# A change to a kernel

A Trainium2 kernel in Tile. Each change is traced through the code before it is run; then its result is given, and at the end why.

## The inputs

From the reference program:

~~~python
kernel_name = 'mk_adj_preln_d2_adj_512_f85b59'
def setup_inputs(seed: int = 0):
    np.random.seed(seed)
    _w = jnp.asarray
    def _rec_inputs():
        import jax
        import jax.numpy as jnp
        _gk = jax.random.key(seed)
        x = -0.0003929 + 0.9999 * jax.random.normal(jax.random.fold_in(_gk, 1), (128, 128, 512), jnp.float32)
        _w = (1.0 + jnp.arange(128, dtype=jnp.float32)) ** -0.5
        _w = _w / _w.mean()
        _pij = jnp.clip(0.0625 * _w[:, None] * _w[None, :], 0.0, 1.0)
        _a = jax.random.uniform(jax.random.fold_in(_gk, 2), (128, 128)) < _pij
        _a = jnp.logical_or(_a, jnp.swapaxes(_a, -1, -2))
        _a = jnp.logical_or(_a, jnp.eye(128, dtype=bool))
        _af = _a.astype(jnp.float32)
        _af = _af * jax.random.uniform(jax.random.fold_in(_gk, 3), (128, 128), jnp.float32, 0.05, 1)
        adj = _af
        return x, adj
    x, adj = _rec_inputs()
    def _L0_gnn_setup():
        import jax, jax.numpy as jnp
        import numpy as np
        B, N, F_IN, F_OUT = (16, 2048, 512, 512)
        key = jax.random.key(seed)
        k1, k2, k3 = jax.random.split(key, 3)
        x = jax.random.normal(k1, (B, N, F_IN), dtype=jnp.float32)
        adj = jax.random.uniform(k2, (N, N), dtype=jnp.float32)
        bound = np.sqrt(6.0 / F_OUT)
        weight = jax.random.uniform(k3, (F_IN, F_OUT), dtype=jnp.float32, minval=-bound, maxval=bound)
        bias = jnp.zeros((F_OUT,), dtype=jnp.float32)
        return {'x': x, 'adj': adj, 'weight': weight, 'bias': bias}
    _L0_gnn_all = _L0_gnn_setup()
    _L0_gnn_in = {k: v for k, v in _L0_gnn_all.items() if k in ('weight', 'bias', )}
    del _L0_gnn_all
    def _L1_gnn_setup():
        import jax, jax.numpy as jnp
        import numpy as np
        B, N, D, H = (4, 2048, 512, 8)
        HD = D // H
        key = jax.random.key(seed)
        ks = jax.random.split(key, 10)
        x = jax.random.normal(ks[0], (B, N, D), dtype=jnp.float32)
        adj = (jax.random.uniform(ks[1], (N, N)) < 0.1).astype(jnp.float32)
        s = 1.0 / np.sqrt(D)
        Wq = jax.random.normal(ks[2], (D, D), dtype=jnp.float32) * s
        Wk = jax.random.normal(ks[3], (D, D), dtype=jnp.float32) * s
        Wv = jax.random.normal(ks[4], (D, D), dtype=jnp.float32) * s
        Wo = jax.random.normal(ks[5], (D, D), dtype=jnp.float32) * s
        bq = jnp.zeros((D,), jnp.float32)
        bk = jnp.zeros((D,), jnp.float32)
        bv = jnp.zeros((D,), jnp.float32)
        bo = jnp.zeros((D,), jnp.float32)
        return {'x': x, 'adj': adj, 'Wq': Wq, 'bq': bq, 'Wk': Wk, 'bk': bk, 'Wv': Wv, 'bv': bv, 'Wo': Wo, 'bo': bo}
    _L1_gnn_all = _L1_gnn_setup()
    _L1_gnn_in = {k: v for k, v in _L1_gnn_all.items() if k in ('Wq', 'bq', 'Wk', 'bk', 'Wv', 'bv', 'Wo', 'bo', )}
    del _L1_gnn_all
    return {
        "x": x,
        "adj": adj,
        "L0_gnn_weight": _L0_gnn_in["weight"],
        "L0_gnn_bias": _L0_gnn_in["bias"],
        "L1_gnn_Wq": _L1_gnn_in["Wq"],
        "L1_gnn_bq": _L1_gnn_in["bq"],
        "L1_gnn_Wk": _L1_gnn_in["Wk"],
        "L1_gnn_bk": _L1_gnn_in["bk"],
        "L1_gnn_Wv": _L1_gnn_in["Wv"],
        "L1_gnn_bv": _L1_gnn_in["bv"],
        "L1_gnn_Wo": _L1_gnn_in["Wo"],
        "L1_gnn_bo": _L1_gnn_in["bo"],
    }
~~~

## The kernel

This version passes the check below.

~~~python
from contextlib import ExitStack
import concourse.bass as bass
import concourse.tile as tile
from concourse import mybir
from concourse.masks import make_identity
from concourse._compat import with_exitstack
F32 = mybir.dt.float32
AF = mybir.ActivationFunctionType
ALU = mybir.AluOpType
AX = mybir.AxisListType
EPS = 1e-5
NEG = 1e9
A11, A12, S1, A22, S2, S3, S4 = range(7)
W11, W21, W22, T1, T2, T3, T4 = range(7)
PRODUCTS = ((A11, W11), (A12, W21), (S1, T1), (S2, T2), (A22, T4), (S3, T3), (S4, W22))
@with_exitstack
def kernel_body(
    ctx: ExitStack,
    tc: tile.TileContext,
    x: bass.AP,
    adj: bass.AP,
    w0: bass.AP,
    b0: bass.AP,
    wq: bass.AP,
    bq: bass.AP,
    wk: bass.AP,
    bk: bass.AP,
    wv: bass.AP,
    bv: bass.AP,
    wo: bass.AP,
    bo: bass.AP,
    out: bass.AP,
):
    nc = tc.nc
    B, N, D = x.shape
    P = 128
    H = 8
    HD = D // H
    NC = D // P
    GB = 4
    NG = B // GB
    SCALE = HD ** -0.5
    const = ctx.enter_context(tc.tile_pool(name="const", bufs=1))
    xp = ctx.enter_context(tc.tile_pool(name="xp", bufs=8))
    hp = ctx.enter_context(tc.tile_pool(name="hp", bufs=3))
    op = ctx.enter_context(tc.tile_pool(name="op", bufs=1))
    qp = ctx.enter_context(tc.tile_pool(name="qp", bufs=1))
    ap = ctx.enter_context(tc.tile_pool(name="ap", bufs=3))
    tp = ctx.enter_context(tc.tile_pool(name="tp", bufs=2))
    sp = ctx.enter_context(tc.tile_pool(name="sp", bufs=6))
    ps_c = ctx.enter_context(tc.tile_pool(name="ps_c", bufs=4, space=bass.MemoryType.PSUM))
    ps_t = ctx.enter_context(tc.tile_pool(name="ps_t", bufs=2, space=bass.MemoryType.PSUM))
    ps_s = ctx.enter_context(tc.tile_pool(name="ps_s", bufs=1, space=bass.MemoryType.PSUM))
    def small_bank(name):
        return ps_t.tile([P, 512], F32, tag="bank", name=name)
    adj_sb = const.tile([P, N], F32, name="adj_sb")
    nc.sync.dma_start(adj_sb, adj)
    xts = {}
    def load_x(g):
        for half in range(2):
            t = xp.tile([P, 2, D], F32, tag="xt", name=f"xt_{g}_{half}")
            b = g * GB + 2 * half
            nc.sync.dma_start(t, x[b : b + 2].rearrange("b n f -> n b f"))
            xts[g, half] = t
    load_x(0)
    w_sb = {}
    w12 = {}
    def load_w(name, w):
        t = const.tile([P, 7, 2, 256], F32, name=f"w_{name}")
        u = hp.tile([P, 2, 256], F32, tag="h", name=f"w12_{name}")
        q = w.rearrange("(k c p) (o f) -> k o p c f", p=P, c=2, f=256)
        nc.scalar.dma_start(t[:, W11], q[0, 0])
        nc.scalar.dma_start(u, q[0, 1])
        nc.scalar.dma_start(t[:, W22], q[1, 1])
        nc.scalar.dma_start(t[:, W21], q[1, 0])
        w_sb[name], w12[name] = t, u
    def combine_w(name):
        t, u = w_sb[name], w12[name]
        nc.vector.tensor_tensor(t[:, T1], u, t[:, W11], ALU.subtract)
        nc.vector.tensor_tensor(t[:, T2], t[:, W22], t[:, T1], ALU.subtract)
        nc.vector.tensor_tensor(t[:, T3], t[:, W22], u, ALU.subtract)
        nc.vector.tensor_tensor(t[:, T4], t[:, W21], t[:, T2], ALU.subtract)
    def load_b(name, b):
        t = const.tile([P, D], F32, name=f"b_{name}")
        nc.scalar.dma_start(t, b.partition_broadcast(P))
        return t
    load_w("0", w0)
    b0_bc = load_b("0", b0)
    ident = const.tile([P, P], F32, name="ident")
    make_identity(nc, ident)
    mhalf = const.tile([P, 2], F32, name="mhalf")
    nc.vector.memset(mhalf, -0.5)
    deg = const.tile([P, 1], F32, name="deg")
    nc.vector.tensor_reduce(deg, adj_sb, AX.X, ALU.add)
    pos = const.tile([P, 1], F32, name="pos")
    nc.vector.tensor_scalar(pos, deg, 0.0, None, ALU.is_gt)
    degc = const.tile([P, 1], F32, name="degc")
    nc.vector.tensor_scalar(degc, deg, 1.1754944e-38, None, ALU.max)
    dis = const.tile([P, 1], F32, name="dis")
    nc.gpsimd.tensor_tensor(dis, degc, mhalf[:, 0:1], ALU.pow)
    disz = const.tile([P, 1], F32, name="disz")
    nc.vector.tensor_tensor(disz, dis, pos, ALU.mult)
    an = const.tile([P, N], F32, name="an")
    nc.vector.tensor_scalar(an, adj_sb, disz, None, ALU.mult)
    pt_an = small_bank("pt_an")
    nc.tensor.transpose(pt_an[:, :N], an, ident)
    ant = const.tile([P, N], F32, name="ant")
    nc.vector.tensor_scalar(ant, pt_an[:, :N], disz, None, ALU.mult)
    msk = const.tile([P, N], F32, name="msk")
    nc.vector.tensor_scalar(msk, adj_sb, 1.0, NEG, ALU.subtract, ALU.mult)
    combine_w("0")
    def norm_scale_shift(src, name):
        st = sp.tile([P, 2, 6], F32, tag="st", name=f"st_{name}")
        mv = sp.tile([P, 2, 2], F32, tag="mv", name=f"mv_{name}")
        for j in range(2):
            nc.vector.bn_stats(st[:, j, :], src[:, j, :])
            nc.vector.bn_aggr(mv[:, j, :], st[:, j, :])
        ve = sp.tile([P, 2], F32, tag="ve", name=f"ve_{name}")
        nc.vector.tensor_scalar(ve, mv[:, :, 1], EPS, None, ALU.add)
        rs = sp.tile([P, 2], F32, tag="rs", name=f"rs_{name}")
        nc.gpsimd.tensor_tensor(rs, ve, mhalf, ALU.pow)
        nb = sp.tile([P, 2], F32, tag="nb", name=f"nb_{name}")
        nc.vector.scalar_tensor_tensor(nb, mv[:, :, 0], -1.0, rs, ALU.mult, ALU.mult)
        return rs, nb
    def normalised(src, j, scale_shift, name):
        rs, nb = scale_shift
        h = hp.tile([P, D], F32, tag="h", name=name)
        nc.scalar.activation(h, src[:, j, :], AF.Relu, bias=nb[:, j : j + 1], scale=rs[:, j : j + 1])
        return h
    def add_bias(t, bias):
        nc.gpsimd.tensor_tensor(t, t, bias.unsqueeze(1).to_broadcast([P, 2, D]), ALU.add)
    def operands(name):
        return op.tile([P, 7, 2, 2, P], F32, tag=f"op_{name[0]}", name=f"op_{name}")
    def blocks_of(t, b):
        half, j = divmod(b, 2)
        return t[:, 2 * half : 2 * half + 2, :, j, :]
    def combine_a(t):
        nc.vector.tensor_tensor(t[:, S3], t[:, A11], t[:, S1], ALU.subtract)
        nc.vector.tensor_tensor(t[:, S1], t[:, S1], t[:, A22], ALU.add)
        nc.vector.tensor_tensor(t[:, S2], t[:, S1], t[:, A11], ALU.subtract)
        nc.vector.tensor_tensor(t[:, S4], t[:, A12], t[:, S2], ALU.subtract)
    def products(bank, a, w, n, first, weights_stay):
        i, k = PRODUCTS[n]
        for c in range(2):
            for r in range(2):
                if weights_stay:
                    lhsT, rhs = w[:, k, c, r * P : (r + 1) * P], a[:, i, c].rearrange("p j n -> p (j n)")
                else:
                    lhsT, rhs = a[:, i, c, r, :], w[:, k, c, :]
                nc.tensor.matmul(
                    bank[:, r, :],
                    lhsT,
                    rhs,
                    start=first and c == 0 and r == 0,
                    stop=True,
                    skip_group_check=True,
                )
    def projection(name, a, w, first_read, second_read, weights_stay):
        banks = {}
        def step(n):
            def bank(key):
                if key not in banks:
                    banks[key] = ps_c.tile([P, 2, 256], F32, tag="chain", name=f"c{key}_{name}")
                return banks[key]
            key = "abdacad"[n]
            fresh = key not in banks
            t = bank(key)
            products(t, a(), w_sb[w], n, fresh, weights_stay)
            if n == 0:
                first_read((0, 0), t)
            elif n == 1:
                second_read((0, 0), t)
            elif n == 2:
                first_read((1, 1), t)
            elif n == 3:
                first_read((0, 1), t)
            elif n == 4:
                first_read((1, 0), t)
            elif n == 5:
                second_read((1, 0), t)
                second_read((1, 1), t)
            else:
                second_read((0, 1), t)
        return [lambda n=n: step(n) for n in range(7)]
    scale1, op_a, op_h, op_o = {}, {}, {}, {}
    def ln1(g, half):
        scale1[g, half] = norm_scale_shift(xts[g, half], f"1_{g}_{half}")
    def gcn_mix(g, b):
        half, j = divmod(b, 2)
        if b == 0:
            op_a[g] = operands(f"a_{g}")
        h = normalised(xts[g, half], j, scale1[g, half], f"h_{g}_{b}")
        pa = small_bank(f"pa_{g}_{b}")
        for c in range(NC):
            nc.tensor.matmul(pa[:, c * P : (c + 1) * P], h[:, c * P : (c + 1) * P], ant, start=True, stop=True)
        nc.vector.tensor_copy(blocks_of(op_a[g], b), pa.rearrange("p (y c n) -> p y c n", y=2, c=2))
        if j == 1:
            add_bias(xts[g, half], b0_bc)
        if b == GB - 1:
            combine_a(op_a[g])
    def residual_reads(g):
        def read(block, bank):
            half, y = block
            t = xts[g, half][:, :, y * 256 : (y + 1) * 256]
            nc.vector.tensor_tensor(t, bank, t, ALU.add)
        return read
    def gcn_weight(g):
        read = residual_reads(g)
        return projection(f"w_{g}", lambda: op_a[g], "0", read, read, False)
    h2s = {}
    def ln2(g, half):
        t = xts[g, half]
        s = norm_scale_shift(t, f"2_{g}_{half}")
        h2s[g, half] = s
    def transpose_h(g, b):
        half, j = divmod(b, 2)
        if b == 0:
            op_h[g] = operands(f"h_{g}")
        h2 = normalised(xts[g, half], j, h2s[g, half], f"h2_{g}_{b}")
        pt = small_bank(f"pt_{g}_{b}")
        for c in range(NC):
            nc.tensor.transpose(pt[:, c * P : (c + 1) * P], h2[:, c * P : (c + 1) * P], ident)
        nc.scalar.copy(blocks_of(op_h[g], b), pt.rearrange("p (y c n) -> p y c n", y=2, c=2))
        if j == 1:
            add_bias(xts[g, half], bo_bc)
        if b == GB - 1:
            combine_a(op_h[g])
    qs, ks, vs = {}, {}, {}
    def qk(g, i):
        nm, store = (("q", qs), ("k", ks))[i]
        def region(block):
            half, y = block
            return store[g][:, 2 * y : 2 * y + 2, half * 256 : (half + 1) * 256]
        def first_read(block, bank):
            if g not in store:
                store[g] = qp.tile([P, NC, GB * P], F32, tag=nm, name=f"{nm}_{g}")
            dst = region(block)
            for r in range(2):
                oc = 2 * block[1] + r
                nc.scalar.activation(
                    dst[:, r, :], bank[:, r, :], AF.Identity, bias=bqk[:, i, oc : oc + 1], scale=1.0
                )
        def second_read(block, bank):
            dst = region(block)
            nc.vector.tensor_tensor(dst, bank, dst, ALU.add)
        return projection(f"{nm}_{g}", lambda: op_h[g], nm, first_read, second_read, True)
    def values(g):
        def region(block):
            half, y = block
            return vs[g][:, 2 * half : 2 * half + 2, y * 256 : (y + 1) * 256]
        def first_read(block, bank):
            if g not in vs:
                vs[g] = qp.tile([P, GB, D], F32, tag="v", name=f"v_{g}")
            nc.scalar.copy(region(block), bank)
        def second_read(block, bank):
            dst = region(block)
            nc.vector.tensor_tensor(dst, bank, dst, ALU.add)
        return projection(f"v_{g}", lambda: op_h[g], "v", first_read, second_read, False)
    atts, aTs = {}, {}
    def scores(g, b):
        cols = slice(b * P, (b + 1) * P)
        pss = ps_s.tile([P, 2, NC, P], F32, tag="pss", name=f"pss_{g}_{b}")
        for c in range(NC):
            for p in range(2):
                rows = slice(p * HD, (p + 1) * HD)
                nc.tensor.matmul(pss[:, p, c, :], qs[g][rows, c, cols], ks[g][rows, c, cols], start=True, stop=True)
        att = ap.tile([P, H, P], F32, tag="att", name=f"att_{g}_{b}")
        nc.vector.scalar_tensor_tensor(
            att,
            pss.rearrange("q p c k -> q (p c) k"),
            SCALE,
            msk.unsqueeze(1).to_broadcast([P, H, P]),
            ALU.mult,
            ALU.add,
        )
        nmx = sp.tile([P, H], F32, tag="nmx", name=f"nmx_{g}_{b}")
        nc.vector.tensor_reduce(nmx, att, AX.X, ALU.max, negate=True)
        sm = sp.tile([P, H], F32, tag="sm", name=f"sm_{g}_{b}")
        for h in range(H):
            nc.scalar.activation(
                att[:, h, :], att[:, h, :], AF.Exp, bias=nmx[:, h : h + 1], scale=1.0, accum_out=sm[:, h : h + 1]
            )
        rsm = sp.tile([P, H], F32, tag="rsm", name=f"rsm_{g}_{b}")
        nc.vector.reciprocal(rsm, sm)
        nc.gpsimd.tensor_tensor(att, att, rsm.unsqueeze(2).to_broadcast([P, H, P]), ALU.mult)
        atts[g, b] = att
    def transpose_att(g, b):
        att = atts.pop((g, b))
        aT = tp.tile([P, H, P], F32, tag="aT", name=f"aT_{g}_{b}")
        for p in range(2):
            pt = small_bank(f"paT_{g}_{b}_{p}")
            for c in range(NC):
                nc.tensor.transpose(pt[:, c * P : (c + 1) * P], att[:, p * NC + c, :], ident)
            dst = aT[:, p * NC : (p + 1) * NC, :].rearrange("k c q -> k (c q)")
            if p == 0:
                nc.scalar.copy(dst, pt)
            else:
                nc.vector.tensor_copy(dst, pt)
        aTs[g, b] = aT
    def attend(g, b):
        if b == 0:
            op_o[g] = operands(f"o_{g}")
        aT = aTs.pop((g, b))
        po = small_bank(f"po_{g}_{b}")
        for c in range(NC):
            for p in range(2):
                h = 2 * c + p
                nc.tensor.matmul(
                    po[p * HD : (p + 1) * HD, c * P : (c + 1) * P],
                    vs[g][:, b, h * HD : (h + 1) * HD],
                    aT[:, p * NC + c, :],
                    start=True,
                    stop=True,
                )
        nc.scalar.copy(blocks_of(op_o[g], b), po.rearrange("p (y c n) -> p y c n", y=2, c=2))
        if b == GB - 1:
            combine_a(op_o[g])
    def attention_out(g):
        read = residual_reads(g)
        return projection(f"y_{g}", lambda: op_o[g], "o", read, read, False)
    def store(g):
        for half in range(2):
            b = g * GB + 2 * half
            nc.sync.dma_start(out[b : b + 2].rearrange("b n f -> n b f"), xts.pop((g, half)))
    def small(t, place):
        n, a, p = t + 1, t, t - 1
        return {
            "W0": [(attend, p, 0)],
            "W1": [(transpose_h, a, 2)],
            "W2": [(transpose_att, p, 2)],
            "W3": [(transpose_h, a, 3)],
            "W4": [(attend, p, 1)],
            "W6": [(transpose_att, p, 3)],
            "Q0": [(attend, p, 2), (ln2, n, 0)],
            "Q1": [(ln2, n, 1), (ln1, n + 1, 0)],
            "Q2": [(ln1, n + 1, 1)],
            "Q3": [(attend, p, 3)],
            "K0": [(gcn_mix, n + 1, 0)],
            "K2": [(gcn_mix, n + 1, 1)],
            "K4": [(gcn_mix, n + 1, 2)],
            "K6": [(gcn_mix, n + 1, 3)],
            "V1": [(scores, a, 0)],
            "V5": [(scores, a, 1)],
            "Y1": [(transpose_att, a, 0)],
            "Y2": [(scores, a, 2)],
            "Y3": [(transpose_h, n, 0)],
            "Y5": [(transpose_att, a, 1), (transpose_h, n, 1)],
            "Y6": [(scores, a, 3)],
        }.get(place, [])
    def steps(t, place):
        for f, g, *rest in small(t, place):
            if 0 <= g < NG:
                f(g, *rest)
    with tc.manual_schedule(engines={mybir.EngineType.PE}):
        ln1(0, 0)
        ln1(0, 1)
        for b in range(GB):
            gcn_mix(0, b)
        for name, w in (("q", wq), ("k", wk), ("v", wv), ("o", wo)):
            load_w(name, w)
            if name == "q":
                bqk = const.tile([P, 2, NC], F32, name="bqk")
                with nc.allow_non_contiguous_dma(reason="two bias vectors, once"):
                    nc.scalar.dma_start(bqk[:, 0, :], bq.rearrange("(c p) -> p c", p=P))
                    nc.scalar.dma_start(bqk[:, 1, :], bk.rearrange("(c p) -> p c", p=P))
            if name == "o":
                bo_bc = load_b("o", bo)
                bv_c = const.tile([P, NC], F32, name="bv_c")
                with nc.allow_non_contiguous_dma(reason="one bias vector, once"):
                    nc.scalar.dma_start(bv_c, bv.rearrange("(c p) -> p c", p=P))
                bvb = hp.tile([P, NC, P], F32, tag="h", name="bvb")
                nc.vector.tensor_copy(bvb, bv_c.unsqueeze(2).to_broadcast([P, NC, P]))
                pb = small_bank("pb")
                t, u = w_sb["o"], w12["o"]
                for y, rows in enumerate(((t[:, W11], t[:, W21]), (u, t[:, W22]))):
                    for c in range(NC):
                        nc.tensor.matmul(
                            pb[:, y * 256 : (y + 1) * 256],
                            bvb[:, c, :],
                            rows[c // 2][:, c % 2, :],
                            start=(c == 0),
                            stop=(c == NC - 1),
                        )
                nc.vector.tensor_tensor(bo_bc, pb, bo_bc, ALU.add)
            combine_w(name)
        for t in range(-1, NG + 1):
            if 0 <= t + 2 < NG:
                load_x(t + 2)
            for kind, g, seven in (
                ("W", t + 1, gcn_weight),
                ("Q", t, lambda g: qk(g, 0)),
                ("K", t, lambda g: qk(g, 1)),
                ("V", t, values),
                ("Y", t - 1, attention_out),
            ):
                dense = seven(g) if 0 <= g < NG else [None] * 7
                for n in range(7):
                    steps(t, f"{kind}{n}")
                    if dense[n] is not None:
                        dense[n]()
            if 0 <= t - 1 < NG:
                store(t - 1)
_INS = [
    "x",
    "adj",
    "L0_gnn_weight",
    "L0_gnn_bias",
    "L1_gnn_Wq",
    "L1_gnn_bq",
    "L1_gnn_Wk",
    "L1_gnn_bk",
    "L1_gnn_Wv",
    "L1_gnn_bv",
    "L1_gnn_Wo",
    "L1_gnn_bo",
]
_OUTS = [((128, 128, 512), "float32")]
def kernel(**inputs):
    import numpy as _np
    import concourse.bacc as _bacc
    import concourse.tile as _tile
    from concourse import mybir as _mybir
    from concourse.bass_utils import run_bass_kernel_spmd as _run
    nc = _bacc.Bacc("TRN2", target_bir_lowering=False, num_devices=1)
    arrays, args = {}, []
    for name in _INS:
        a = _np.ascontiguousarray(inputs[name])
        arrays[f"in_{name}_dram"] = a
        args.append(nc.dram_tensor(f"in_{name}_dram", a.shape, _mybir.dt.from_np(a.dtype), kind="ExternalInput").ap())
    for i, (shape, dtype) in enumerate(_OUTS):
        dt = _mybir.dt.from_np(_np.dtype(dtype))
        args.append(nc.dram_tensor(f"out_{i}_dram", shape, dt, kind="ExternalOutput").ap())
    with _tile.TileContext(nc) as tc:
        kernel_body(tc, *args)
    r = _run(nc, [arrays], core_ids=[0])
    got = tuple(r.results[0][f"out_{i}_dram"] for i in range(len(_OUTS)))
    return got[0]
~~~

## The check

Each version is built for the chip and then run in the instruction-level simulator with its race detector on. The run must end, and the outputs must be finite and agree with the reference within bounds. A version can fail by a data race, a semaphore race, a deadlock, NaN or inf, wrong values, a read of memory that it has not written, or a refusal by the build. The simulator fills memory that was never written with NaN and refuses most reads of bytes that still belong to an earlier tile. Tile gives a tile its slot at its first write; tiles of one tag take their slots in the order in which the code first writes them, while other ready work may be reordered; a deadlock over slots is found when the kernel is built.

## Change 1, to the kernel above

~~~diff
--- before.py
+++ after.py
@@ -62,53 +62,80 @@
             b = g * GB + 2 * half
             nc.sync.dma_start(t, x[b : b + 2].rearrange("b n f -> n b f"))
             xts[g, half] = t
+    w_sb, w12 = {}, {}
+    def load_w(name, w, spare):
+        t = const.tile([P, 7, 2, 256], F32, name=f"w_{name}")
+        q = w.rearrange("(k c p) (o f) -> k o p c f", p=P, c=2, f=256)
+        nc.sync.dma_start(t[:, W11], q[0, 0])
+        nc.sync.dma_start(t[:, W21], q[1, 0])
+        nc.sync.dma_start(spare, q[0, 1])
+        nc.sync.dma_start(t[:, W22], q[1, 1])
+        w_sb[name], w12[name] = t, spare
+    def load_b(name, b):
+        t = const.tile([P, D], F32, name=f"b_{name}")
+        nc.sync.dma_start(t, b.partition_broadcast(P))
+        return t
+    spare = [ap.tile([P, 2, 2, 256], F32, tag="att", name=f"w12_{i}") for i in range(3)]
     load_x(0)
-    w_sb = {}
-    w12 = {}
-    def load_w(name, w):
-        t = const.tile([P, 7, 2, 256], F32, name=f"w_{name}")
-        u = hp.tile([P, 2, 256], F32, tag="h", name=f"w12_{name}")
-        q = w.rearrange("(k c p) (o f) -> k o p c f", p=P, c=2, f=256)
-        nc.scalar.dma_start(t[:, W11], q[0, 0])
-        nc.scalar.dma_start(u, q[0, 1])
-        nc.scalar.dma_start(t[:, W22], q[1, 1])
-        nc.scalar.dma_start(t[:, W21], q[1, 0])
-        w_sb[name], w12[name] = t, u
+    load_w("0", w0, spare[0][:, 0])
+    b0_bc = load_b("0", b0)
+    load_x(1)
+    load_w("q", wq, spare[1][:, 0])
+    bqk = const.tile([P, 2, NC], F32, name="bqk")
+    with nc.allow_non_contiguous_dma(reason="two bias vectors, once"):
+        nc.sync.dma_start(bqk[:, 0, :], bq.rearrange("(c p) -> p c", p=P))
+        nc.sync.dma_start(bqk[:, 1, :], bk.rearrange("(c p) -> p c", p=P))
+    load_w("k", wk, spare[1][:, 1])
+    load_w("o", wo, spare[2][:, 0])
+    bo_bc = load_b("o", bo)
+    bv_c = const.tile([P, NC], F32, name="bv_c")
+    with nc.allow_non_contiguous_dma(reason="one bias vector, once"):
+        nc.sync.dma_start(bv_c, bv.rearrange("(c p) -> p c", p=P))
+    load_w("v", wv, spare[2][:, 1])
+    ident = const.tile([P, P], F32, name="ident")
+    mhalf = const.tile([P, 2], F32, name="mhalf")
+    ant = const.tile([P, N], F32, name="ant")
+    msk = const.tile([P, N], F32, name="msk")
+    def constants():
+        make_identity(nc, ident)
+        nc.vector.memset(mhalf, -0.5)
+        deg = const.tile([P, 1], F32, name="deg")
+        nc.vector.tensor_reduce(deg, adj_sb, AX.X, ALU.add)
+        degc = const.tile([P, 1], F32, name="degc")
+        nc.vector.tensor_scalar(degc, deg, 1.1754944e-38, None, ALU.max)
+        dis = const.tile([P, 1], F32, name="dis")
+        nc.gpsimd.tensor_tensor(dis, degc, mhalf[:, 0:1], ALU.pow)
+        pos = const.tile([P, 1], F32, name="pos")
+        nc.vector.tensor_scalar(pos, deg, 0.0, None, ALU.is_gt)
+        nc.vector.tensor_scalar(msk, adj_sb, 1.0, NEG, ALU.subtract, ALU.mult)
+        disz = const.tile([P, 1], F32, name="disz")
+        nc.vector.tensor_tensor(disz, dis, pos, ALU.mult)
+        an = const.tile([P, N], F32, name="an")
+        nc.vector.tensor_scalar(an, adj_sb, disz, None, ALU.mult)
+        pt_an = small_bank("pt_an")
+        nc.tensor.transpose(pt_an[:, :N], an, ident)
+        nc.vector.tensor_scalar(ant, pt_an[:, :N], disz, None, ALU.mult)
     def combine_w(name):
         t, u = w_sb[name], w12[name]
         nc.vector.tensor_tensor(t[:, T1], u, t[:, W11], ALU.subtract)
         nc.vector.tensor_tensor(t[:, T2], t[:, W22], t[:, T1], ALU.subtract)
+        nc.vector.tensor_tensor(t[:, T4], t[:, W21], t[:, T2], ALU.subtract)
         nc.vector.tensor_tensor(t[:, T3], t[:, W22], u, ALU.subtract)
-        nc.vector.tensor_tensor(t[:, T4], t[:, W21], t[:, T2], ALU.subtract)
-    def load_b(name, b):
-        t = const.tile([P, D], F32, name=f"b_{name}")
-        nc.scalar.dma_start(t, b.partition_broadcast(P))
-        return t
-    load_w("0", w0)
-    b0_bc = load_b("0", b0)
-    ident = const.tile([P, P], F32, name="ident")
-    make_identity(nc, ident)
-    mhalf = const.tile([P, 2], F32, name="mhalf")
-    nc.vector.memset(mhalf, -0.5)
-    deg = const.tile([P, 1], F32, name="deg")
-    nc.vector.tensor_reduce(deg, adj_sb, AX.X, ALU.add)
-    pos = const.tile([P, 1], F32, name="pos")
-    nc.vector.tensor_scalar(pos, deg, 0.0, None, ALU.is_gt)
-    degc = const.tile([P, 1], F32, name="degc")
-    nc.vector.tensor_scalar(degc, deg, 1.1754944e-38, None, ALU.max)
-    dis = const.tile([P, 1], F32, name="dis")
-    nc.gpsimd.tensor_tensor(dis, degc, mhalf[:, 0:1], ALU.pow)
-    disz = const.tile([P, 1], F32, name="disz")
-    nc.vector.tensor_tensor(disz, dis, pos, ALU.mult)
-    an = const.tile([P, N], F32, name="an")
-    nc.vector.tensor_scalar(an, adj_sb, disz, None, ALU.mult)
-    pt_an = small_bank("pt_an")
-    nc.tensor.transpose(pt_an[:, :N], an, ident)
-    ant = const.tile([P, N], F32, name="ant")
-    nc.vector.tensor_scalar(ant, pt_an[:, :N], disz, None, ALU.mult)
-    msk = const.tile([P, N], F32, name="msk")
-    nc.vector.tensor_scalar(msk, adj_sb, 1.0, NEG, ALU.subtract, ALU.mult)
-    combine_w("0")
+    def output_bias():
+        bvb = hp.tile([P, NC, P], F32, tag="h", name="bvb")
+        nc.vector.tensor_copy(bvb, bv_c.unsqueeze(2).to_broadcast([P, NC, P]))
+        pb = small_bank("pb")
+        t, u = w_sb["o"], w12["o"]
+        for y, rows in enumerate(((t[:, W11], t[:, W21]), (u, t[:, W22]))):
+            for c in range(NC):
+                nc.tensor.matmul(
+                    pb[:, y * 256 : (y + 1) * 256],
+                    bvb[:, c, :],
+                    rows[c // 2][:, c % 2, :],
+                    start=(c == 0),
+                    stop=(c == NC - 1),
+                )
+        nc.vector.tensor_tensor(bo_bc, pb, bo_bc, ALU.add)
     def norm_scale_shift(src, name):
         st = sp.tile([P, 2, 6], F32, tag="st", name=f"st_{name}")
         mv = sp.tile([P, 2, 2], F32, tag="mv", name=f"mv_{name}")
@@ -129,16 +156,16 @@
         return h
     def add_bias(t, bias):
         nc.gpsimd.tensor_tensor(t, t, bias.unsqueeze(1).to_broadcast([P, 2, D]), ALU.add)
-    def operands(name):
-        return op.tile([P, 7, 2, 2, P], F32, tag=f"op_{name[0]}", name=f"op_{name}")
+    def operands(tag, name):
+        return op.tile([P, 7, 2, 2, P], F32, tag=tag, name=name)
     def blocks_of(t, b):
         half, j = divmod(b, 2)
         return t[:, 2 * half : 2 * half + 2, :, j, :]
-    def combine_a(t):
-        nc.vector.tensor_tensor(t[:, S3], t[:, A11], t[:, S1], ALU.subtract)
-        nc.vector.tensor_tensor(t[:, S1], t[:, S1], t[:, A22], ALU.add)
-        nc.vector.tensor_tensor(t[:, S2], t[:, S1], t[:, A11], ALU.subtract)
-        nc.vector.tensor_tensor(t[:, S4], t[:, A12], t[:, S2], ALU.subtract)
+    def combine_a(engine, t):
+        engine.tensor_tensor(t[:, S3], t[:, A11], t[:, S1], ALU.subtract)
+        engine.tensor_tensor(t[:, S1], t[:, S1], t[:, A22], ALU.add)
+        engine.tensor_tensor(t[:, S2], t[:, S1], t[:, A11], ALU.subtract)
+        engine.tensor_tensor(t[:, S4], t[:, A12], t[:, S2], ALU.subtract)
     def products(bank, a, w, n, first, weights_stay):
         i, k = PRODUCTS[n]
         for c in range(2):
@@ -188,16 +215,16 @@
     def gcn_mix(g, b):
         half, j = divmod(b, 2)
         if b == 0:
-            op_a[g] = operands(f"a_{g}")
+            op_a[g] = operands("op_o" if g == 1 else "op_a", f"op_a_{g}")
         h = normalised(xts[g, half], j, scale1[g, half], f"h_{g}_{b}")
         pa = small_bank(f"pa_{g}_{b}")
         for c in range(NC):
             nc.tensor.matmul(pa[:, c * P : (c + 1) * P], h[:, c * P : (c + 1) * P], ant, start=True, stop=True)
-        nc.vector.tensor_copy(blocks_of(op_a[g], b), pa.rearrange("p (y c n) -> p y c n", y=2, c=2))
+        nc.scalar.copy(blocks_of(op_a[g], b), pa.rearrange("p (y c n) -> p y c n", y=2, c=2))
         if j == 1:
             add_bias(xts[g, half], b0_bc)
         if b == GB - 1:
-            combine_a(op_a[g])
+            combine_a(nc.vector if g < 2 else nc.gpsimd, op_a[g])
     def residual_reads(g):
         def read(block, bank):
             half, y = block
@@ -215,7 +242,7 @@
     def transpose_h(g, b):
         half, j = divmod(b, 2)
         if b == 0:
-            op_h[g] = operands(f"h_{g}")
+            op_h[g] = operands("op_h", f"op_h_{g}")
         h2 = normalised(xts[g, half], j, h2s[g, half], f"h2_{g}_{b}")
         pt = small_bank(f"pt_{g}_{b}")
         for c in range(NC):
@@ -224,7 +251,7 @@
         if j == 1:
             add_bias(xts[g, half], bo_bc)
         if b == GB - 1:
-            combine_a(op_h[g])
+            combine_a(nc.vector, op_h[g])
     qs, ks, vs = {}, {}, {}
     def qk(g, i):
         nm, store = (("q", qs), ("k", ks))[i]
@@ -297,9 +324,12 @@
             else:
                 nc.vector.tensor_copy(dst, pt)
         aTs[g, b] = aT
-    def attend(g, b):
+    def attend(g, b0):
+        for b in (b0, b0 + 1):
+            attend_one(g, b)
+    def attend_one(g, b):
         if b == 0:
-            op_o[g] = operands(f"o_{g}")
+            op_o[g] = operands("op_o", f"op_o_{g}")
         aT = aTs.pop((g, b))
         po = small_bank(f"po_{g}_{b}")
         for c in range(NC):
@@ -314,90 +344,84 @@
                 )
         nc.scalar.copy(blocks_of(op_o[g], b), po.rearrange("p (y c n) -> p y c n", y=2, c=2))
         if b == GB - 1:
-            combine_a(op_o[g])
+            combine_a(nc.vector if g == NG - 1 else nc.gpsimd, op_o[g])
     def attention_out(g):
         read = residual_reads(g)
         return projection(f"y_{g}", lambda: op_o[g], "o", read, read, False)
     def store(g):
-        for half in range(2):
+        for half in (1, 0):
             b = g * GB + 2 * half
             nc.sync.dma_start(out[b : b + 2].rearrange("b n f -> n b f"), xts.pop((g, half)))
-    def small(t, place):
-        n, a, p = t + 1, t, t - 1
-        return {
-            "W0": [(attend, p, 0)],
-            "W1": [(transpose_h, a, 2)],
-            "W2": [(transpose_att, p, 2)],
-            "W3": [(transpose_h, a, 3)],
-            "W4": [(attend, p, 1)],
-            "W6": [(transpose_att, p, 3)],
-            "Q0": [(attend, p, 2), (ln2, n, 0)],
-            "Q1": [(ln2, n, 1), (ln1, n + 1, 0)],
-            "Q2": [(ln1, n + 1, 1)],
-            "Q3": [(attend, p, 3)],
-            "K0": [(gcn_mix, n + 1, 0)],
-            "K2": [(gcn_mix, n + 1, 1)],
-            "K4": [(gcn_mix, n + 1, 2)],
-            "K6": [(gcn_mix, n + 1, 3)],
-            "V1": [(scores, a, 0)],
-            "V5": [(scores, a, 1)],
-            "Y1": [(transpose_att, a, 0)],
-            "Y2": [(scores, a, 2)],
-            "Y3": [(transpose_h, n, 0)],
-            "Y5": [(transpose_att, a, 1), (transpose_h, n, 1)],
-            "Y6": [(scores, a, 3)],
-        }.get(place, [])
+    plan = {}
+    def at(slot, place, f, *args):
+        plan.setdefault((slot, place), []).append((f, *args))
+    for g in range(NG):
+        last = g == NG - 1
+        if g == 1:
+            for half in range(2):
+                at(-1, "W0", ln1, g, half)
+            for b in range(GB):
+                at(-1, ("W1", "W2", "W4", "W5")[b], gcn_mix, g, b)
+        elif g > 1:
+            at(g - 2, "Q1", ln1, g, 0)
+            at(g - 2, "Q2", ln1, g, 1)
+            for b in range(GB):
+                at(g - 2, ("K0", "K2", "K4", "K6")[b], gcn_mix, g, b)
+        at(g - 1, "Q0", ln2, g, 0)
+        at(g - 1, "Q0", ln2, g, 1)
+        for b in range(GB):
+            at(*((g, ("W3", "W4", "W5", "W6")[b]) if g == 0 else (g - (b < 2), ("Y2", "Y4", "W0", "W3")[b])), transpose_h, g, b)
+        for b in range(GB):
+            if b == 3 and not last:
+                at(g + 1, "W2", scores, g, b)
+                at(g + 1, "W2", attend, g, 0)
+                at(g + 1, "V1", attend, g, 2)
+            else:
+                at(g, ("V1", "V3", "V5", "Y0")[b] if last else ("V1", "V5", "Y3")[b], scores, g, b)
+        if last:
+            for b in range(3):
+                at(g, ("Y1", "Y3", "Y5")[b], transpose_att, g, b)
+            at(g, "Y6", attend, g, 0)
+            at(g + 1, "W0", transpose_att, g, 3)
+            at(g + 1, "W0", attend, g, 2)
+        else:
+            for b in range(GB):
+                at(g + b // 2, ("Y1", "Y5", "W4", "Q3")[b], transpose_att, g, b)
     def steps(t, place):
-        for f, g, *rest in small(t, place):
-            if 0 <= g < NG:
-                f(g, *rest)
+        for f, *args in plan.get((t, place), ()):
+            f(*args)
     with tc.manual_schedule(engines={mybir.EngineType.PE}):
-        ln1(0, 0)
-        ln1(0, 1)
-        for b in range(GB):
-            gcn_mix(0, b)
-        for name, w in (("q", wq), ("k", wk), ("v", wv), ("o", wo)):
-            load_w(name, w)
-            if name == "q":
-                bqk = const.tile([P, 2, NC], F32, name="bqk")
-                with nc.allow_non_contiguous_dma(reason="two bias vectors, once"):
-                    nc.scalar.dma_start(bqk[:, 0, :], bq.rearrange("(c p) -> p c", p=P))
-                    nc.scalar.dma_start(bqk[:, 1, :], bk.rearrange("(c p) -> p c", p=P))
-            if name == "o":
-                bo_bc = load_b("o", bo)
-                bv_c = const.tile([P, NC], F32, name="bv_c")
-                with nc.allow_non_contiguous_dma(reason="one bias vector, once"):
-                    nc.scalar.dma_start(bv_c, bv.rearrange("(c p) -> p c", p=P))
-                bvb = hp.tile([P, NC, P], F32, tag="h", name="bvb")
-                nc.vector.tensor_copy(bvb, bv_c.unsqueeze(2).to_broadcast([P, NC, P]))
-                pb = small_bank("pb")
-                t, u = w_sb["o"], w12["o"]
-                for y, rows in enumerate(((t[:, W11], t[:, W21]), (u, t[:, W22]))):
-                    for c in range(NC):
-                        nc.tensor.matmul(
-                            pb[:, y * 256 : (y + 1) * 256],
-                            bvb[:, c, :],
-                            rows[c // 2][:, c % 2, :],
-                            start=(c == 0),
-                            stop=(c == NC - 1),
-                        )
-                nc.vector.tensor_tensor(bo_bc, pb, bo_bc, ALU.add)
-            combine_w(name)
+        with tc.manual_schedule(
+            engines={mybir.EngineType.DVE, mybir.EngineType.Activation, mybir.EngineType.Pool}
+        ):
+            constants()
+            ln1(0, 0)
+            gcn_mix(0, 0)
+            gcn_mix(0, 1)
+            ln1(0, 1)
+            combine_w("0")
+            gcn_mix(0, 2)
+            gcn_mix(0, 3)
         for t in range(-1, NG + 1):
-            if 0 <= t + 2 < NG:
+            if 2 <= t + 2 < NG:
                 load_x(t + 2)
-            for kind, g, seven in (
+            for kind, g, dense_of in (
                 ("W", t + 1, gcn_weight),
                 ("Q", t, lambda g: qk(g, 0)),
                 ("K", t, lambda g: qk(g, 1)),
                 ("V", t, values),
                 ("Y", t - 1, attention_out),
             ):
-                dense = seven(g) if 0 <= g < NG else [None] * 7
+                dense = dense_of(g) if 0 <= g < NG else [None] * 7
                 for n in range(7):
                     steps(t, f"{kind}{n}")
                     if dense[n] is not None:
                         dense[n]()
+                if (t, kind) == (-1, "W"):
+                    combine_w("q")
+                    output_bias()
+                    for name in "kvo":
+                        combine_w(name)
             if 0 <= t - 1 < NG:
                 store(t - 1)
 _INS = [
~~~

### Trace

1. The diff, hunk by hunk.
 - Loads: all weight and bias DMAs move to `nc.sync`. The W12 blocks go to three `spare` tiles of pool `ap`, tag `att` (bufs=3). `load_x(1)` is issued early.
 - `constants()` and `output_bias()` become functions, and T4 is computed before T3.
 - `operands(tag, name)` takes a tag; `combine_a(engine, t)` takes an engine.
 - `gcn_mix`: group 1 takes tag `op_o`, the copy moves to ScalarE, and `combine_a` runs on Pool from g=2.
 - `transpose_h`: new call forms only.
 - `attend` handles two blocks per call.
 - `store` reverses the halves.
 - `small` is replaced by `plan`, with new places for some of the small steps. This touches tags `att` (3), `aT` (2), `bank` (2), `pss` (1), `v` (1) and `op_*` (1).
 - The prologue is ordered on DVE, Activation and Pool as well as PE; `combine_w` for q, k, v and o and the output bias follow the W phase at t=-1.

2. Spare tiles. `[P, 2, 2, 256]` is 1024 floats per partition, the size of `att` `[P, 8, 128]`, so the slot does not grow. Writers: `load_w("0", w0, spare[0][:, 0])`, then q and k into halves of spare[1], then o and v into halves of spare[2]. Is any half read unwritten? `combine_w` reads `w12[name]`, exactly the half its load filled, and `output_bias` reads `u` for o the same way. `spare[0][:, 1]` has no reader. The first scores come at t=0 V1, after every `combine_w` has been written. Closed.

3. Legality of the moved work. Pool runs `combine_a` on `op_*` tiles, which lie in SBUF, so the Trainium skill's bar on GpSimd touching PSUM is not met. The ScalarE copy in `gcn_mix` reads PSUM and writes fp32 SBUF. `combine_a` keeps its order: S3 from the old S1, then the new S1, S2, S4. T4 needs T2, W21 and nothing from T3, so the swap in `combine_w` is harmless.

4. Inputs of the prologue. `constants()` writes `mhalf`, `ident`, `ant` before `ln1(0,0)` and `gcn_mix(0,0)` use them. `pos` precedes `disz`. `combine_w("0")` precedes gcn_weight(0) at t=-1. `bo_bc` receives its sum at t=-1 after W, before `transpose_h(0,1)` at t=0 W4 adds it. Closed by the lines `if (t, kind) == (-1, "W")` and `output_bias()`.

5. Tag `op_o` shared with op_a_1. op_a_1 is written at t=-1 W1..W5 and read by gcn_weight(1) at t=0 W. op_o_0 is first written by `attend(0,0)` at (1, W2), later on PE. op_a_2 starts at t=0 K0, after gcn_weight(0) at t=-1. op_h_1 starts at (0, Y2), after values(0). No cycle.

6. x slots. `xp` has 8 slots, four groups of two halves. `if 2 <= t + 2 < NG` skips t=-1 because group 1 is already loaded. At t=2, load_x(4) reuses group 0, stored at the end of t=1. Closed.

7. A middle group, g=5. Scores: (5,V1), (5,V5), (5,Y3), (6,W2). Attention transposes: (5,Y1), (5,Y5), (6,W4), (6,Q3). Attends: blocks 0,1 at (6,W2), blocks 2,3 at (6,V1). For `att`, at most three are live. For `aT` with two slots: aT0, aT1 fill, both are freed at (6,W2), then aT2, aT3 fill and are freed at (6,V1). This fits.

8. Does `v` with one slot stick? values(6) step V0 has a ScalarE copy that first writes v_6, while attend(5,2) and (5,3) read v_5 at V1, later in the code. The copy must wait for those matmuls. On PE the attends come directly after the V0 products. They need aT2, aT3 and `bank` slots, none of which depends on v_6. ScalarE is not under manual order here, so the `po` copies may overtake the waiting copy. Bank `a` is needed again only at n=3. It closes.

9. The last group, g=31, takes a different branch. Scores come at V1, V3, V5, Y0. The fourth `att` needs att0's slot, freed by `transpose_att(31,0)` at Y1. The score matmuls at Y0 write only `pss`, and PE goes on to Y1. Block 3's DVE write then follows. This closes.

10. `aT` in the last group. The lines are `at(g, ("Y1", "Y3", "Y5")[b], transpose_att, g, b)` and `at(g, "Y6", attend, g, 0)`. The pool is `tc.tile_pool(name="tp", bufs=2)`, which the diff leaves alone. Is a slot free for the third aT at Y5?
 - (31,V1): attend(30,2) frees both slots.
 - (31,Y1): aT_31_0 takes one slot.
 - (31,Y3): aT_31_1 takes the other.
 - (31,Y5): aT_31_2 needs a slot. The only reader of aT_31_0 is `attend_one(31,0)`, at Y6. So the first write of aT_31_2 must wait for Y6.

11. Can PE reach and finish Y6? At Y5, `transpose_att(31,2)` runs four transposes into `paT_31_2_0` and four into `paT_31_2_1`. Both are tag `bank` of `ps_t`, which has bufs=2. Their evacuations are `nc.scalar.copy(dst, pt)` and `nc.vector.tensor_copy(dst, pt)`, with `dst` inside aT_31_2, so both copies are held for lack of an `aT` slot. Both banks stay occupied. The Y5 products use `ps_c` and proceed. At Y6, `po = small_bank("po_31_0")` is a third `bank` tile, and its first write is the attend matmul.

12. The cycle in full: attend_one(31,0)'s matmul waits for a `bank` slot. That slot waits for a copy out of a paT tile. The copy waits for an `aT` slot. The `aT` slot waits for the release of aT_31_0 or aT_31_1, which only attend_one(31,0) or attend_one(31,1) can give. Could reordering break it? First writes of one tag follow code order, so po_31_0 cannot go before paT_31_2_1, and PE is under `manual_schedule` as well. Freeing work on ScalarE or DVE cannot help, since both copies target the tile without a slot. Other `aT` holders, groups 30 and earlier, are already gone, so no spare slot exists.

13. Remaining places. attend(31,0) would also first write op_o_31 while op_o_30 is still read by the Y6 products of attention_out(30). Its two `po` tiles would fill both banks, but the Y6 products need only `ps_c` and would release op_o_30. That part alone would not stick. `store` with the halves reversed pops both tiles after their residual reads. Every place named in `plan` lies within t=-1..32, including (32, W0).

14. Weighing. Values, operands, sharing of `op_o` and the order around `v` hold. The circular wait of step 12 involves `aT` (2 slots) and `bank` (2 slots) at t=31, Y5 to Y6, and exists on every schedule that the tag order permits. It should be met while the kernel is built, before any output exists. The forecast is a deadlock over slots.

Verdict before the run: it deadlocks (chance of passing: 4 in 100).

### Result

The version deadlocked.

~~~text
DeadlockException: Deadlock detected!
Tile aT_31_2_17343 (needed by I-17349, InstTensorCopy from kernel.py::323) is waiting for a slot of tag 'aT' of pool 'tp' (bufs=2); all of that tag's slots are held by aT_31_0_17294, aT_31_1_17319.
Tile po_31_0_17363 (needed by I-17364, InstMatmult from kernel.py::338) is waiting for a slot of tag 'bank' of pool 'ps_t' (bufs=2); all of that tag's slots are held by paT_31_2_0_17344, paT_31_2_1_17350.
If the tiles on a line above must be live at the same time, raise bufs= for their tag or give some of them another tag.
  line 457, in kernel: with _tile.TileContext(nc) as tc:
~~~

## Trying a fix

Steps 10 to 12 found this fault: aT_31_2 lacks an `aT` slot, held by aT_31_0 and aT_31_1 (bufs=2); po_31_0 lacks a `bank` slot, held by paT_31_2_0 and paT_31_2_1 (bufs=2). The third transpose must follow `attend(31,0)` and also the Y6 products that release op_o_30.

~~~diff
--- before.py
+++ after.py
@@ -380,7 +380,8 @@
                 at(g, ("V1", "V3", "V5", "Y0")[b] if last else ("V1", "V5", "Y3")[b], scores, g, b)
         if last:
-            for b in range(3):
-                at(g, ("Y1", "Y3", "Y5")[b], transpose_att, g, b)
+            for b in range(2):
+                at(g, ("Y1", "Y3")[b], transpose_att, g, b)
             at(g, "Y6", attend, g, 0)
+            at(g + 1, "W0", transpose_att, g, 2)
             at(g + 1, "W0", transpose_att, g, 3)
             at(g + 1, "W0", attend, g, 2)
~~~

At Y6 both banks are free for po_31_0 and po_31_1; the Y6 products release op_o_30, so their copies can finish. At (32, W0) both `aT` slots then come free for blocks 2 and 3. Only att_31_1, att_31_2 and att_31_3 stay live meanwhile, which three slots hold. No space is added. The remaining risk is a race hidden behind the deadlock, since the build never got past it. Chance of passing: 90 in 100.

The patched version passed the check.

The run confirms that the wait is gone and that op_o_31 may follow op_o_30 under `op_o`; it was made in the simulator, not on a chip. The patch cures the fault for the check and gives up the third transposes' place among the Y products. The forecast's "Only att_31_1, att_31_2 and att_31_3 stay live meanwhile" is false: att_31_1 is last read at Y3. The printed plan shows no other place to mend.

## Why change 1 failed

A tile's slot is released by its last access, here its last reader. If that reader stands later in PE's order than a tile that needs the slot, and itself needs a PSUM slot held by the copies into that tile, no order frees either. The rule comes from the check's text and from the code. Before the change, `"W0": [(attend, p, 0)]` stood before `"W2": [(transpose_att, p, 2)]`, so one `aT` slot was free in time, in every group.

On a chip. The build stops while the instructions are being ordered, so no program exists and nothing reaches a chip.

The trace in hindsight. Steps 10 to 12 decided the case and hold. The closing of step 13, op_o_31 against op_o_30, could not be seen in the failing build; the patched version keeps that overlap and passes, as its argument predicts: after the attends at Y6 only `ps_c` banks are needed. That is also why the third transpose stands after the Y6 products and not before them. The passing run also bears out the closings on the spare tiles and on op_a_1 under `op_o`, whose lines it keeps.

To carry over. When a hand-written PE order moves producers and consumers, count for every branch, the last group's too, how many tiles of a tag are written before the last reader of the earliest one. Then check whether the copies held back occupy the PSUM slots that this reader needs.
